# A change to a kernel

A Trainium2 kernel in Tile for eight cores. Each change is traced through the code before it is run; then its result is given, and at the end why.

## The inputs

From the reference program:

~~~python
kernel_name = 'mk_xattn_ffn_d1_seqx_r8_4cc2b4'
~~~

The reference program's inputs, by name, type and shape, before any split over the cores:

~~~text
x: bfloat16 [64, 128, 128]
ctx_1024: bfloat16 [64, 77, 128]
L0_xattn_W_ih: bfloat16 [512, 256]
L0_xattn_W_hh: bfloat16 [512, 128]
L0_xattn_b_ih: bfloat16 [512]
L0_xattn_b_hh: bfloat16 [512]
L0_xattn_Wq: bfloat16 [128, 128]
L0_xattn_Wout: bfloat16 [128, 256]
L0_xattn_b_out: bfloat16 [128]
L0_ffn_gate_w: bfloat16 [8, 128]
L0_ffn_gate_b: bfloat16 [8]
L0_ffn_expert_w: bfloat16 [8, 128, 128]
L0_ffn_expert_b: bfloat16 [8, 128]
~~~

## The kernel

This version passes the check below.

~~~python
from concourse import bass, mybir
from concourse.libnrt import PhysicalAddress, get_dma_mask_from_physical, ultra_logical_to_physical_nc
from concourse.masks import make_identity
BF = mybir.dt.bfloat16
F32 = mybir.dt.float32
I32 = mybir.dt.int32
U32 = mybir.dt.uint32
AF = mybir.ActivationFunctionType
OP = mybir.AluOpType
AX = mybir.AxisListType
ET = mybir.EngineType
NCORE = 8
B = 8
T = 128
D = 128
S = 77
NE = 8
NS = 2
NB = B // NS
NK = 4
HT = T // 2
IBLK = 42
RB = 7
GIDX = (3, 0, 2, 1)
TINY = 2.0 ** -100
TINY_BITS = 27 << 23
SIGN_BIT = -2147483648
SCORE_LIMIT = 64.0
PERIOD = 2491
LAG = 296
FILL = (2119, 1891)
OFF = dict(PA=0, AG=254, AO=315, DS=467, A2=692, DH=883, PK=1132, PW=1240,
           AE=1411, PZ=1666, DR=1818, DSC=2035, A4=2236,
           D2=(980, 1070), DM=(570, 957), DB=(1256, 1326), DC=(1465, 1540), DI=(1665, 2210))
def input_shard_spec():
    r = ("core_a", "core_b", "hbm")
    return {"x": (r, None, None), "ctx_1024": (r, None, None)}
def kernel(tc, ins, outs):
    nc = tc.nc
    x, ctx = ins["x"], ins["ctx_1024"]
    wih, whh = ins["L0_xattn_W_ih"], ins["L0_xattn_W_hh"]
    bih, bhh = ins["L0_xattn_b_ih"], ins["L0_xattn_b_hh"]
    wq, wout, bout = ins["L0_xattn_Wq"], ins["L0_xattn_Wout"], ins["L0_xattn_b_out"]
    gw, gb = ins["L0_ffn_gate_w"], ins["L0_ffn_gate_b"]
    ew, eb = ins["L0_ffn_expert_w"], ins["L0_ffn_expert_b"]
    out = outs[0]
    with tc.sbuf_pool(name="const", bufs=1) as cp:
        x_tok = cp.tile([128, NK, 2, D], BF, name="x_tok")
        ctx_tok = cp.tile([S, B, D], BF, name="ctx_tok")
        wih_n = cp.tile([128, 4, 256], BF, name="wih_n")
        whh_n = cp.tile([128, 4, 128], BF, name="whh_n")
        wq_n = cp.tile([128, 128], BF, name="wq_n")
        wout_n = cp.tile([128, 256], BF, name="wout_n")
        brow = cp.tile([128, 4, 128], BF, name="brow")
        bo_bc = cp.tile([S, 128], BF, name="bo_bc")
        ew_n = cp.tile([128, NE, 128], BF, name="ew_n")
        ebT = cp.tile([128, NE], BF, name="ebT")
        ew_z = cp.tile([128, NE, 128], BF, name="ew_z")
        gw_n = cp.tile([NE, 128], BF, name="gw_n")
        gb_bc = cp.tile([B, NE], BF, name="gb_bc")
        warm = cp.tile([128, 1], F32, name="warm")
        xr = x.rearrange("(k h) (t w) d -> h t k (w d)", h=2, w=2)
        xv = x_tok[:].rearrange("p k w d -> p k (w d)")
        nc.sync.dma_start(out=xv[0:64], in_=xr[0])
        nc.scalar.dma_start(out=xv[64:128], in_=xr[1])
        nc.sync.dma_start(out=wih_n[:], in_=wih.rearrange("(g p) k -> p g k", p=128))
        nc.scalar.dma_start(out=ctx_tok[:], in_=ctx.rearrange("b s c -> s b c"))
        order = tc.manual_schedule(engines={ET.PE, ET.DVE, ET.Pool, ET.Activation})
        order.__enter__()
        nc.gpsimd.memset(brow[:], 0.0)
        nc.sync.dma_start(out=wq_n[:], in_=wq[:, :])
        nc.sync.dma_start(out=wout_n[:], in_=wout[:, :])
        nc.sync.dma_start(out=brow[0:1, :, :], in_=bih.rearrange("(o g n) -> o g n", o=1, g=4))
        nc.sync.dma_start(out=brow[1:2, :, :], in_=bhh.rearrange("(o g n) -> o g n", o=1, g=4))
        nc.sync.dma_start(out=whh_n[:], in_=whh.rearrange("(g p) k -> p g k", p=128))
        nc.sync.dma_start(out=bo_bc[:], in_=bout.rearrange("(o n) -> o n", o=1).to_broadcast((S, 128)))
        nc.sync.dma_start(out=ew_n[:], in_=ew.rearrange("e o d -> o e d"))
        nc.sync.dma_start(out=gw_n[:], in_=gw[:, :])
        nc.sync.dma_start(out=gb_bc[:], in_=gb.rearrange("(o n) -> o n", o=1).to_broadcast((B, NE)))
        nc.sync.dma_start(out=ebT[:], in_=eb.rearrange("e o -> o e"))
        busy = cp.tile([128, 512], BF, name="busy")
        nc.vector.memset(busy[:], 0.0)
        nc.vector.memset(warm[:], 0.0)
        nc.scalar.activation(warm[:], warm[:], AF.Exp)
        ident = cp.tile([128, 128], BF, name="ident")
        make_identity(nc, ident[:])
        ones_w = cp.tile([128, IBLK * NB], BF, name="ones_w")
        nc.vector.memset(ones_w[:], 0.0)
        nc.vector.memset(ones_w[0:2, :], 1.0)
        ones = cp.tile([128, 128], BF, name="ones")
        nc.vector.memset(ones[:], 1.0)
        KT = cp.tile([128, B, 128], BF, name="KT")
        nc.gpsimd.memset(KT[:, :, S:], 0.0)
        V = cp.tile([128, B, 128], BF, name="V")
        nc.gpsimd.memset(V[64:128], 0.0)
        zones = cp.tile([128, 128], BF, name="zones")
        nc.vector.memset(zones[:], 0.0)
        nc.vector.memset(zones[:S, :], 1.0)
        half = cp.tile([128, B], F32, name="half")
        nc.vector.memset(half[:], -0.5)
        TT = [cp.tile([128, NB, 10], F32, name=f"TT{s}") for s in range(NS)]
        RZ = [cp.tile([128, NB, 2], F32, name=f"RZ{s}") for s in range(NS)]
        for s in range(NS):
            nc.gpsimd.memset(TT[s][:], 0.0)
            nc.gpsimd.memset(RZ[s][:], 0.0)
            nc.gpsimd.memset(TT[s][:, :, 2:4], 1.0)
            nc.gpsimd.memset(TT[s][:, :, 6], 1.0 / TINY)
            nc.gpsimd.memset(TT[s][:, :, 8:10], TINY)
        xT = cp.tile([128, B, T], BF, name="xT")
        wx = cp.tile([128, 4, 128], BF, name="wx")
        wa = cp.tile([128, 4, 128], BF, name="wa")
        wh = cp.tile([128, 4, 128], BF, name="wh")
        woc = cp.tile([128, 128], BF, name="woc")
        woh = cp.tile([128, 128], BF, name="woh")
        ctxT = cp.tile([128, B, S], BF, name="ctxT")
        ewT = cp.tile([128, NE, 128], BF, name="ewT")
        gwT = cp.tile([128, NE], F32, name="gwT")
        attnT = cp.tile([128, NK, 2, 2, HT], BF, name="attnT")
        unsafe = cp.tile([1, 1], I32, name="unsafe")
        def ln_stats(src, tag, mid=None):
            st = cp.tile([128, B, 6], F32, name="st" + tag)
            mv = cp.tile([128, B, 2], F32, name="mv" + tag)
            ve = cp.tile([128, B], F32, name="ve" + tag)
            rs = cp.tile([128, B], F32, name="rs" + tag)
            for q in range(2):
                js = range(4 * q, 4 * q + 4)
                cs = slice(4 * q, 4 * q + 4)
                for j in js:
                    nc.vector.bn_stats(out=st[:, j, :], in_=src(j))
                for j in js:
                    nc.vector.bn_aggr(out=mv[:, j, :], in_=st[:, j, :])
                nc.vector.tensor_scalar_add(ve[:, cs], mv[:, cs, 1], 1e-5)
                nc.gpsimd.tensor_tensor(out=rs[:, cs], in0=ve[:, cs], in1=half[:, cs], op=OP.pow)
                if mid and q == 0:
                    mid()
            return mv, rs
        x3 = x_tok[:].rearrange("p k w d -> p (k w) d")
        gpool_cm = tc.psum_pool(name="gp", bufs=1)
        gpool = gpool_cm.__enter__()
        if True:
            GF = [gpool.tile([128, T, NB], F32, name=f"GF{s}") for s in range(NS)]
            GB = [gpool.tile([128, 512], F32, name=f"GI{s}") for s in range(NS)]
            GI = [GB[s][:, 0:IBLK * 3 * NB].rearrange("p (c k b) -> p c k b", k=3, b=NB) for s in range(NS)]
            xp = [GF[s][:].rearrange("p t b -> p (t b)").rearrange("p (j d) -> p j d", d=D) for s in range(NS)]
            def mm(o, l, r, start=False):
                return nc.tensor.matmul(o, l, r, start=start, stop=True, skip_group_check=True)
            def xs(s, t0, n):
                return xT[:, s * NB:(s + 1) * NB, t0:t0 + n].rearrange("p b t -> p t b")
            def refill(s, g, q):
                k = q % 3
                t0 = g * RB
                c0 = t0 % IBLK
                n = min(RB, T - t0)
                dst = GI[s][:, c0:c0 + n, k, :]
                if q < 3:
                    mm(dst, wx[:, GIDX[1 + k], :], xs(s, t0, n), start=(g + q == 0))
                else:
                    mm(dst, brow[:, GIDX[1 + k], :], ones_w[:, 0:n * NB])
            def fill_f(s, q, part):
                dst = GF[s][:, 32 * q:32 * q + 32, :]
                if part == 0:
                    mm(dst, wx[:, GIDX[0], :], xs(s, 32 * q, 32), start=(q == 0))
                else:
                    mm(dst, brow[:, GIDX[0], :], ones_w[:, 0:128])
            with tc.psum_pool(name="pp", bufs=1) as pp:
                pd = pp.tile([128, 512], F32, name="tx")
                for _ in range(9):
                    nc.tensor.matmul(pd[:], busy[:, 0:128], busy[:])
                xh = cp.tile([128, B, D], BF, name="xh")
                mv1, rs1 = ln_stats(lambda j: x3[:, j, :], "a", lambda: nc.vector.tensor_scalar_mul(wih_n[:, 2, :], wih_n[:, 2, :], 2.0))
                pw_ = pp.tile([128, 8, 128], BF, name="tw")
                for g in (0, 1, 3, 2):
                    nc.tensor.transpose(pw_[:, g, :], wih_n[:, g, 0:128], ident[:])
                for g in range(2):
                    nc.tensor.transpose(pw_[:, 4 + g, :], wout_n[:, 128 * g:128 * g + 128], ident[:])
                pc = []
                for h in range(2):
                    p = pp.tile([128, 4, 128], BF, name=f"tc{h}")
                    for i in range(4):
                        nc.tensor.transpose(p[:, i, :S], ctx_tok[:, 4 * h + i, :], ident[:S, :S])
                    pc.append(p)
                nc.scalar.copy(ctxT[:, 0:4, :], pc[0][:, :, :S])
                nc.scalar.copy(wx[:], pw_[:, 0:4, :])
                nc.scalar.copy(ctxT[:, 4:8, :], pc[1][:, :, :S])
                nc.scalar.mul(brow[0:2, 2, :], brow[0:2, 2, :], 2.0)
                def norm_x(s):
                    for j in range(4 * s, 4 * s + 4):
                        nc.vector.tensor_scalar(out=xh[:, j, :], in0=x3[:, j, :], scalar1=mv1[:, j, 0:1],
                                                scalar2=rs1[:, j:j + 1], op0=OP.subtract, op1=OP.mult)
                def norm_t(s):
                    p = pp.tile([128, 4, 128], BF, name="tx")
                    for i in range(4):
                        nc.tensor.transpose(p[:, i, :], xh[:, 4 * s + i, :], ident[:])
                    nc.scalar.copy(xT[:, 4 * s:4 * s + 4, :].rearrange("p (k h) (t w) -> p k w h t", h=2, w=2),
                                   p[:].rearrange("p (k w) (h t) -> p k w h t", k=2, h=2))
                def fill(s):
                    fill_f(s, 0, 0)
                    fill_f(s, 0, 1)
                    for g in range(2):
                        for q in range(6):
                            refill(s, g, q)
                def kmat(h):
                    pk = pp.tile([128, 4, S], F32, name=f"tc{h}")
                    nc.tensor.matmul(pk[:], wq_n[:], ctxT[:, 4 * h:4 * h + 4, :])
                    nc.scalar.mul(KT[:, 4 * h:4 * h + 4, :S], pk[:], 0.5)
                def vmat(h):
                    pv = pp.tile([S, 4, 128], F32, name=f"tc{h}")
                    for i in range(4):
                        nc.tensor.matmul(pv[:, i, :], ctxT[:, 4 * h + i, :], woc[:], start=(i == 0), stop=True, skip_group_check=True)
                    nc.vector.tensor_tensor(out=V[:S, 4 * h:4 * h + 4, :], in0=pv[:], in1=bo_bc[:].unsqueeze(1).to_broadcast((S, 4, 128)), op=OP.add)
                def warmer(n, name):
                    for _ in range(n):
                        nc.tensor.matmul(pp.tile([128, 512], F32, name=name)[:], busy[:, 0:128], busy[:])
                kmat(0)
                norm_x(0)
                norm_t(0)
                nc.vector.tensor_copy(woc[:], pw_[:, 4, :])
                nc.vector.tensor_scalar_mul(whh_n[:, 2, :], whh_n[:, 2, :], 2.0)
                nc.vector.tensor_scalar_mul(woh[:], pw_[:, 5, :], 0.5)
                norm_x(1)
                kmat(1)
                p = pp.tile([128, 8, 128], BF, name="tw")
                for g in range(4):
                    nc.tensor.transpose(p[:, g, :], whh_n[:, g, :], ident[:])
                for g in range(4):
                    nc.tensor.transpose(p[:, 4 + g, :], wih_n[:, g, 128:256], ident[:])
                nc.scalar.mul(wh[:], p[:, 0:4, :], 0.5)
                vmat(0)
                fill(0)
                norm_t(1)
                vmat(1)
                nc.scalar.copy(wa[:], p[:, 4:8, :])
                fill(1)
                rr = cp.tile([128, B, 2, 2], BF, name="rr")
                rm = cp.tile([128, B, 2, 2], BF, name="rm")
                ones8 = cp.tile([B, 128], F32, name="ones8")
                id8 = cp.tile([B, B], F32, name="id8")
                xb = cp.tile([128, B, D], BF, name="xb")
                x2T = cp.tile([128, B, 2, 128], BF, name="x2T")
                nc.gpsimd.memset(rr[:], 0.0)
                nc.gpsimd.memset(rm[:], 0.0)
                nc.gpsimd.memset(ones8[:], 1.0)
                nc.gpsimd.tensor_copy(id8[:], ident[:B, :B])
                nc.gpsimd.memset(x2T[:], 0.0)
                nc.gpsimd.memset(xb[:], 1.0)
                kneg = cp.tile([128, B, S], BF, name="kneg")
                kabs = cp.tile([128, B, S], BF, name="kabs")
                nc.gpsimd.tensor_scalar(out=kneg[:], in0=KT[:, :, :S], scalar1=-1.0, scalar2=0.0, op0=OP.mult, op1=OP.max)
                nc.gpsimd.tensor_scalar(out=kabs[:], in0=KT[:, :, :S], scalar1=0.0, scalar2=None, op0=OP.max)
                nc.gpsimd.tensor_add(kabs[:], kabs[:], kneg[:])
                ksum = cp.tile([1, B, S], F32, name="ksum")
                kmax = cp.tile([1, 1], F32, name="kmax")
                nc.gpsimd.tensor_reduce(out=ksum[:], in_=kabs[:], axis=AX.C, op=OP.add)
                nc.gpsimd.tensor_reduce(out=kmax[:], in_=ksum[:], axis=AX.XYZWC, op=OP.max)
                nc.gpsimd.tensor_scalar(out=unsafe[:], in0=kmax[:], scalar1=SCORE_LIMIT / 2, scalar2=None, op0=OP.is_gt)
                nc.gpsimd.tensor_tensor(out=ew_z[:], in0=ew_n[:], in1=ew_n[:, :, 0:1].to_broadcast((128, NE, 128)), op=OP.subtract)
                nc.gpsimd.tensor_copy(ew_z[:, :, 0:1], ebT[:].unsqueeze(2))
                order.__exit__(None, None, None)
            with tc.psum_pool(name="sp", bufs=1) as sp:
                TF = [cp.tile([128, NB], F32, name=f"TF{s}") for s in range(NS)]
                H = [cp.tile([128, NB], BF, name=f"H{s}") for s in range(NS)]
                EX = [cp.tile([128, NB], BF, name=f"E{s}") for s in range(NS)]
                CZ = [cp.tile([128, NB, 5], F32, name=f"CZ{s}") for s in range(NS)]
                CB = [cp.tile([128, NB], I32, name=f"CB{s}") for s in range(NS)]
                SB = [sp.tile([128, 9, NB], F32, name=f"SB{s}") for s in range(NS)]
                UX = [sp.tile([128, 64], F32, name=f"UB{s}") for s in range(NS)]
                UB = [UX[s][:, 0:4 * NB].rearrange("p (a b) -> p a b", a=4) for s in range(NS)]
                blk = [TT[s][:].rearrange("p j c -> p (j c)").rearrange("p (m w) -> p m w", w=2) for s in range(NS)]
                igf = [TT[s][:, :, 1:10].rearrange("p j (k w) -> p k j w", w=3)[:, :, :, 0] for s in range(NS)]
                cflat = [SB[s][:, 4:9, :].rearrange("p a b -> p (a b)") for s in range(NS)]
                cst = [cflat[s].rearrange("p (j q) -> p j q", q=5)[:, :, 4] for s in range(NS)]
                ug = [UB[s][:, 0:2, :].rearrange("p a b -> p (a b)") for s in range(NS)]
                uv = [ug[s].rearrange("p (j q) -> p j q", q=2) for s in range(NS)]
                yf = [UB[s][:, 2:4, :].rearrange("p a b -> p (a b)") for s in range(NS)]
                yv = [yf[s].rearrange("p (k h q) -> p k h q", q=2, h=2)[:, :, :, 1] for s in range(NS)]
                semA = [tc.alloc_semaphore(f"semA{s}") for s in range(NS)]
                semD = [tc.alloc_semaphore(f"semD{s}") for s in range(NS)]
                semP = [tc.alloc_semaphore(f"semP{s}") for s in range(NS)]
                semE = [tc.alloc_semaphore(f"semE{s}") for s in range(NS)]
                semC = [tc.alloc_semaphore(f"semC{s}") for s in range(NS)]
                semY = [tc.alloc_semaphore(f"semY{s}") for s in range(NS)]
                cnt = {}
                def inc(ins, sem, key):
                    ins.then_inc(sem, 1)
                    cnt[id(sem)] = cnt.get(id(sem), 0) + 1
                    cnt[key] = cnt[id(sem)]
                def wt(ins, sem, key):
                    return ins.wait_op(sem, cnt[key], "sem-ge")
                def at(j):
                    return attnT[:, j // 2, j % 2, :, :].rearrange("p h t -> p (h t)")
                st2 = cp.tile([128, B, 6], F32, name="st2")
                mv2 = cp.tile([128, B, 2], F32, name="mv2")
                ve2 = cp.tile([128, B], F32, name="ve2")
                rs2 = cp.tile([128, B], F32, name="rs2")
                def stats2(q):
                    js = range(4 * q, 4 * q + 4)
                    ops = [nc.vector.bn_stats(out=st2[:, j, :], in_=xp[j // 4][:, j % 4, :]) for j in js]
                    ops += [nc.vector.bn_aggr(out=mv2[:, j, :], in_=st2[:, j, :]) for j in js]
                    ops.append(nc.vector.tensor_scalar_add(ve2[:, 4 * q:4 * q + 4], mv2[:, 4 * q:4 * q + 4, 1], 1e-5))
                    return ops
                def gi(s, t):
                    return GI[s][:, t % IBLK, :, :]
                def two(ap):
                    return ap.rearrange("p (k h) -> p k h", h=2)
                def stage(name, s, t):
                    h = H[s]
                    A, Dv, Pe = semA[s], semD[s], semP[s]
                    key = (name, s, t)
                    if name == "PA":
                        if t:
                            i3 = gi(s, t)
                            a = attnT[:, 2 * s:2 * s + 2, (t - 1) % 2, :, (t - 1) // 2]
                            for k in range(3):
                                i = mm(two(i3[:, k, :]), wa[:, GIDX[1 + k], :], a)
                                if k == 0:
                                    wt(i, A, ("A4", s, t - 1))
                            inc(i, Pe, key)
                            i = mm(two(GF[s][:, t, :]), wa[:, GIDX[0], :], a)
                            inc(i, Pe, ("PAO", s, t))
                    elif name == "AG":
                        i = nc.scalar.activation(igf[s], gi(s, t), AF.Tanh, scale=0.5)
                        if t:
                            wt(i, Pe, ("PA", s, t))
                        inc(i, semC[s], key)
                    elif name == "AO":
                        i = nc.scalar.activation(TF[s][:], GF[s][:, t, :], AF.Tanh, scale=0.5)
                        if t:
                            wt(i, Pe, ("PAO", s, t))
                        inc(i, A, key)
                    elif name == "DS":
                        i = nc.vector.tensor_tensor_scan(out=cflat[s], data0=blk[s][:, :, 0], data1=blk[s][:, :, 1],
                                                         initial=0.0, op0=OP.mult, op1=OP.add)
                        i.wait_op(semC[s], 2 * t + 1, "sem-ge")
                        inc(i, Dv, key)
                    elif name == "D2":
                        if t + 1 < T:
                            i = nc.vector.tensor_tensor_scan(out=CZ[s][:].rearrange("p j q -> p (j q)"), data0=blk[s][:, :, 0], data1=blk[s][:, :, 1],
                                                             initial=0.0, op0=OP.mult, op1=OP.add)
                            inc(i, semE[s], key)
                    elif name == "DB":
                        if t + 1 < T:
                            i = nc.vector.tensor_scalar(out=CB[s][:], in0=CZ[s][:, :, 4].bitcast(I32), scalar1=SIGN_BIT, scalar2=TINY_BITS,
                                                        op0=OP.bitwise_and, op1=OP.bitwise_or)
                            wt(i, semE[s], ("D2", s, t))
                            inc(i, semE[s], key)
                    elif name == "DC":
                        if t + 1 < T:
                            i = nc.vector.scalar_tensor_tensor(out=TT[s][:, :, 8:10], in0=CZ[s][:, :, 4:5].to_broadcast((128, NB, 2)), scalar=0.5,
                                                               in1=CB[s][:].bitcast(F32).unsqueeze(2).to_broadcast((128, NB, 2)), op0=OP.mult, op1=OP.add)
                            wt(i, semE[s], ("DB", s, t))
                            inc(i, semE[s], key)
                    elif name == "DI":
                        if t + 1 < T:
                            i = nc.vector.reciprocal(out=TT[s][:, :, 6], in_=TT[s][:, :, 8])
                            wt(i, semE[s], ("DC", s, t))
                            inc(i, semC[s], key)
                    elif name == "DM":
                        if t + IBLK < T:
                            nc.vector.memset(gi(s, t), 0.0)
                    elif name == "A2":
                        i = nc.scalar.activation(SB[s][:, 2, :], cst[s], AF.Tanh, scale=0.5)
                        wt(i, Dv, ("DS", s, t))
                        inc(i, A, key)
                    elif name == "DH":
                        i = nc.vector.scalar_tensor_tensor(out=h[:], in0=TF[s][:], scalar=1.0, in1=SB[s][:, 2, :], op0=OP.add, op1=OP.mult)
                        wt(i, A, ("A2", s, t))
                        inc(i, Dv, key)
                    elif name == "PK":
                        for j in range(NB):
                            i = mm(SB[s][:, 0, j:j + 1], KT[:, s * NB + j, :], h[:, j:j + 1], start=(j == 0))
                            if j == 0:
                                wt(i, Dv, ("DH", s, t))
                        inc(i, Pe, key)
                    elif name == "PW":
                        mm(uv[s][:, :, 1], woh[:], h[:], start=True)
                        if t + 1 < T:
                            i3 = gi(s, t + 1)
                            mm(GF[s][:, t + 1, :], wh[:, GIDX[0], :], h[:])
                            for k in range(3):
                                mm(i3[:, k, :], wh[:, GIDX[1 + k], :], h[:])
                    elif name == "AE":
                        i = nc.scalar.activation(EX[s][:], SB[s][:, 0, :], AF.Exp)
                        wt(i, Pe, ("PK", s, t))
                        inc(i, A, key)
                    elif name == "PZ":
                        i = mm(SB[s][:, 1, :], zones[:], EX[s][:])
                        wt(i, A, ("AE", s, t))
                        inc(i, Pe, ("PZZ", s, t))
                        for j in range(NB):
                            i = mm(uv[s][:, j, 0:1], V[:, s * NB + j, :], EX[s][:, j:j + 1])
                        inc(i, semY[s], key)
                    elif name == "DR":
                        i = nc.vector.reciprocal(out=RZ[s][:, :, 1], in_=SB[s][:, 1, :])
                        wt(i, Pe, ("PZZ", s, t))
                        inc(i, semY[s], key)
                    elif name == "DSC":
                        i = nc.vector.tensor_tensor_scan(out=yf[s], data0=RZ[s][:].rearrange("p a b -> p (a b)"), data1=ug[s],
                                                         initial=0.0, op0=OP.mult, op1=OP.add)
                        i.wait_op(semY[s], 2 * (t + 1), "sem-ge")
                        inc(i, Dv, key)
                    elif name == "A4":
                        i = nc.scalar.activation(attnT[:, 2 * s:2 * s + 2, t % 2, :, t // 2], yv[s], AF.Tanh)
                        wt(i, Dv, ("DSC", s, t))
                        inc(i, A, key)
                ev = []
                for t in range(T):
                    for s in range(NS):
                        for k, o in OFF.items():
                            ev.append((t * PERIOD + (o[s] if isinstance(o, tuple) else s * LAG + o), k, s, t))
                for s in range(NS):
                    early = [("FI", (s, g), q) for g in range(2, IBLK // RB) for q in range(6)]
                    early += [("FF", (s, q), part) for q in range(1, 4) for part in range(2)]
                    for n, e in enumerate(early):
                        ev.append(((1 + n) * PERIOD + s * LAG + FILL[s],) + e)
                    for g in range(IBLK // RB, (T + RB - 1) // RB):
                        for q in range(6):
                            ev.append(((g * RB - IBLK + RB + 2 + q) * PERIOD + s * LAG + FILL[s], "FI", (s, g), q))
                last = (T - 1) * PERIOD
                ev.append((last + 1819, "X0", 0, 0))
                ev.append((last + 2570, "XA", 0, 0))
                ev.append((last + LAG + 1819, "X0", 1, 0))
                ev.sort(key=lambda e: e[0])
                done = {}
                every_tile = []
                with tc.tile_critical(name="recurrence", done=done):
                    for _, k, a_, b_ in ev:
                        if k == "FI":
                            refill(a_[0], a_[1], b_)
                        elif k == "FF":
                            fill_f(a_[0], a_[1], b_)
                        elif k == "X0":
                            inc(mm(xp[a_], ident[:], x_tok[:, 2 * a_:2 * a_ + 2, :, :], start=True), semP[1], ("X0", a_))
                        elif k == "XA":
                            for j in range(4):
                                i = mm(xp[0][:, j, :], at(j), ident[:])
                                if j == 0:
                                    wt(i, semA[0], ("A4", 0, T - 1))
                            inc(i, semP[1], ("XA", 0))
                        else:
                            stage(k, a_, b_)
                    for s in range(NS):
                        every_tile += [attnT, TT[s], TF[s], CB[s], CZ[s], EX[s], SB[s], UX[s], GF[s], H[s], RZ[s], GB[s]]
                    done[(semP[1], cnt[id(semP[1])])] = [GF[0], GF[1], x_tok, ident]
                    every_tile += [KT, zones, wa, xT, wx, brow, ones_w, wh, woh, V]
                    done[(semA[1], cnt[id(semA[1])])] = every_tile
        redo = nc.values_load(unsafe[0:1, 0:1], min_val=0, max_val=1)
        with tc.If(redo > 0):
            with tc.psum_pool(name="rp", bufs=1) as rp:
                hs = cp.tile([128, B], BF, name="hs")
                ats = cp.tile([128, B], BF, name="ats")
                cs = cp.tile([128, B], F32, name="cs")
                identf = cp.tile([128, 128], F32, name="identf")
                nc.vector.tensor_copy(identf[:], ident[:])
                nc.vector.memset(hs[:], 0.0)
                nc.vector.memset(ats[:], 0.0)
                nc.vector.memset(cs[:], 0.0)
                tg = cp.tile([128, 4, B], F32, name="tg")
                p1 = cp.tile([128, B], F32, name="p1")
                p2 = cp.tile([128, B], F32, name="p2")
                tcs = cp.tile([128, B], F32, name="tcs")
                scs = cp.tile([128, B], F32, name="scs")
                nm = cp.tile([B, 1], F32, name="nm")
                exs = cp.tile([B, S], F32, name="exs")
                zs = cp.tile([B, 1], F32, name="zs")
                rzs = cp.tile([B, 1], F32, name="rzs")
                als = cp.tile([B, 128], BF, name="als")
                alT = cp.tile([128, B], BF, name="alT")
                nc.vector.memset(als[:], 0.0)
                with tc.For_i(0, HT) as t2:
                    for w in range(2):
                        xt = cp.tile([128, B, 1], BF, name="xts")
                        nc.vector.tensor_copy(xt[:], xT[:].rearrange("p b (t w) -> p b t w", w=2)[:, :, bass.ds(t2, 1), w])
                        gp = rp.tile([128, 4, B], F32, name="rgp")
                        for k in range(4):
                            o = gp[:, k, :]
                            nc.tensor.matmul(o, wx[:, k, :], xt[:, :, 0], start=(k == 0), stop=False, skip_group_check=True)
                            nc.tensor.matmul(o, brow[:, k, :], ones_w[:, 0:B], start=False, stop=False, skip_group_check=True)
                            nc.tensor.matmul(o, wh[:, k, :], hs[:], start=False, stop=False, skip_group_check=True)
                            nc.tensor.matmul(o, wa[:, k, :], ats[:], start=False, stop=True, skip_group_check=True)
                        nc.scalar.activation(tg[:], gp[:], AF.Tanh, scale=0.5)
                        nc.vector.scalar_tensor_tensor(out=p1[:], in0=tg[:, 1, :], scalar=1.0, in1=cs[:], op0=OP.add, op1=OP.mult)
                        nc.vector.scalar_tensor_tensor(out=p2[:], in0=tg[:, 0, :], scalar=1.0, in1=tg[:, 2, :], op0=OP.add, op1=OP.mult)
                        nc.vector.tensor_add(p1[:], p1[:], p2[:])
                        nc.vector.tensor_scalar_mul(cs[:], p1[:], 0.5)
                        nc.scalar.activation(tcs[:], cs[:], AF.Tanh)
                        nc.vector.scalar_tensor_tensor(out=hs[:], in0=tg[:, 3, :], scalar=1.0, in1=tcs[:], op0=OP.add, op1=OP.mult)
                        sy = rp.tile([128, 2, B], F32, name="scp")
                        scp = sy[:, 0, :]
                        for b in range(B):
                            nc.tensor.matmul(scp[:, b:b + 1], KT[:, b, :], hs[:, b:b + 1], start=(b == 0), stop=True, skip_group_check=True)
                        nc.vector.tensor_copy(scs[:], scp)
                        sct = rp.tile([B, 128], F32, name="sct")
                        nc.tensor.transpose(sct[:], scs[:], identf[:])
                        nc.vector.reduce_max(out=nm[:], in_=sct[:, 0:S], axis=AX.X)
                        nc.vector.tensor_scalar_mul(nm[:], nm[:], -1.0)
                        nc.scalar.activation(exs[:], sct[:, 0:S], AF.Exp, bias=nm[:, 0:1])
                        nc.vector.reduce_sum(out=zs[:], in_=exs[:], axis=AX.X)
                        nc.vector.reciprocal(out=rzs[:], in_=zs[:])
                        nc.vector.tensor_scalar_mul(als[:, 0:S], exs[:], rzs[:, 0:1])
                        alp = rp.tile([128, B], BF, name="alp")
                        nc.tensor.transpose(alp[:], als[:], ident[:B, :B])
                        nc.vector.tensor_copy(alT[:], alp[:])
                        yps = sy[:, 1, :]
                        nc.tensor.matmul(yps, woh[:], hs[:], start=True, stop=False, skip_group_check=True)
                        for b in range(B):
                            nc.tensor.matmul(yps[:, b:b + 1], V[:, b, :], alT[:, b:b + 1], start=False, stop=True, skip_group_check=True)
                        nc.scalar.activation(ats[:], yps, AF.Tanh)
                        nc.scalar.copy(attnT[:, :, w, :, bass.ds(t2, 1)], ats[:].rearrange("p (k h o) -> p k h o", h=2, o=1))
                mm(xp[0], ident[:], x_tok[:, 0:2, :, :], start=True)
                for j in range(4):
                    mm(xp[0][:, j, :], at(j), ident[:])
        with tc.psum_pool(name="fp", bufs=1) as fp:
            atok = cp.tile([128, B, D], BF, name="atok")
            nc.scalar.activation(warm[:], attnT[:, 3, 1, 1, HT - 1:HT], AF.Gelu)
            def xj(j):
                return xp[j // 4][:, j % 4, :]
            tail = tc.manual_schedule(engines={ET.DVE, ET.PE, ET.Activation})
            tail.__enter__()
            stats2(0)
            nc.gpsimd.tensor_tensor(out=rs2[:, 0:4], in0=ve2[:, 0:4], in1=half[:, 0:4], op=OP.pow)
            for j in range(4, B):
                mm(xj(j), at(j), ident[:])
            stats2(1)
            nc.gpsimd.tensor_tensor(out=rs2[:, 4:8], in0=ve2[:, 4:8], in1=half[:, 4:8], op=OP.pow)
            for q in range(2):
                p = fp.tile([128, 5, 128], BF, name=f"ft{q}")
                for i in range(4):
                    nc.tensor.transpose(p[:, i, :], at(4 * q + i), ident[:])
                if q == 0:
                    nc.tensor.transpose(p[:, 4, :NE], gw_n[:, :], ident[:NE, :NE])
                nc.scalar.copy(atok[:, 4 * q:4 * q + 4, :], p[:, 0:4, :])
                if q == 0:
                    nc.scalar.mul(gwT[:], p[:, 4, :NE], 1.0 / T)
            te = fp.tile([128, 8, 128], BF, name="ft2")
            for e in range(NE):
                nc.tensor.transpose(te[:, e, :], ew_z[:, e, :], ident[:])
            nc.scalar.copy(ewT[:], te[:])
            def warmer(n):
                p = fp.tile([128, 512], F32, name="ft0")
                for _ in range(n):
                    nc.tensor.matmul(p[:], busy[:, 0:128], busy[:])
            warmer(5)
            nmr = cp.tile([128, B], F32, name="nmr")
            rh = cp.tile([128, B], BF, name="rh")
            nh = cp.tile([128, B], BF, name="nh")
            nc.vector.scalar_tensor_tensor(out=nmr[:], in0=mv2[:, :, 0], scalar=-1.0, in1=rs2[:], op0=OP.mult, op1=OP.mult)
            nc.vector.tensor_copy(rh[:], rs2[:])
            nc.gpsimd.tensor_copy(nh[:], nmr[:])
            for h in range(2):
                pr = slice(64 * h, 64 * h + 64)
                nc.vector.tensor_copy(rr[pr, :, h, 0], rh[pr, :])
                nc.vector.tensor_sub(rr[pr, :, h, 1], rs2[pr, :], rh[pr, :])
                nc.gpsimd.tensor_copy(rm[pr, :, h, 0], nh[pr, :])
                nc.gpsimd.tensor_sub(rm[pr, :, h, 1], nmr[pr, :], nh[pr, :])
            gl = fp.tile([128, 256], F32, name="gl")
            pl = gl[:, 0:16].rearrange("p (k h q) -> p k h q", k=NK, h=2)
            for j in range(B):
                nc.tensor.matmul(pl[:, j // 2, :, :], x3[:, j, :], rr[:, j, :, :], start=(j == 0), stop=False, skip_group_check=True)
                nc.tensor.matmul(pl[:, j // 2, :, :], atok[:, j, :], rr[:, j, :, :], start=False, stop=False, skip_group_check=True)
            for j in range(B):
                nc.tensor.matmul(pl[:, j // 2, :, :], ones[:], rm[:, j, :, :], start=False, stop=True, skip_group_check=True)
            xps = [fp.tile([128, 4, 128], BF, name=f"ft{1 + q}") for q in range(2)]
            def norm2(j):
                if 4 <= j < 7:
                    nc.vector.tensor_scalar(out=xb[:, j, 1:], in0=xj(j)[:, 1:], scalar1=rs2[:, j:j + 1], scalar2=nmr[:, j:j + 1],
                                            op0=OP.mult, op1=OP.add)
                else:
                    nc.scalar.activation(xb[:, j, 1:], xj(j)[:, 1:], AF.Identity, bias=nmr[:, j:j + 1], scale=rs2[:, j:j + 1])
            def turn2(j):
                nc.tensor.transpose(xps[j // 4][:, j % 4, :], xb[:, j, :], ident[:])
            def take2(q):
                for h in range(2):
                    nc.scalar.copy(x2T[:, 4 * q:4 * q + 4, h, 64 * h:64 * h + 64], xps[q][:, :, 64 * h:64 * h + 64])
            for j in (4, 5, 6, 0, 1, 2, 3, 7):
                norm2(j)
            for j in (0, 1, 2):
                turn2(j)
            pooled = cp.tile([128, B], F32, name="pooled")
            nc.vector.reduce_sum(out=pooled[:], in_=gl[:, 0:16].rearrange("p (b q) -> p b q", q=2), axis=AX.X)
            lp = gl[0:B, 32:32 + NE]
            nc.tensor.matmul(lp, pooled[:], gwT[:], start=False, stop=True, skip_group_check=True)
            for j in (3, 4, 5, 6, 7):
                turn2(j)
            take2(0)
            take2(1)
            warmer(1)
            lg = cp.tile([B, NE], F32, name="lg")
            nc.vector.tensor_tensor(out=lg[:], in0=lp, in1=gb_bc[:], op=OP.add)
            top = cp.tile([B, 8], F32, name="top")
            idx = cp.tile([B, 8], U32, name="idx")
            rt = cp.tile([B, 4], F32, name="rt")
            rx = cp.tile([B, B, 4], F32, name="rx")
            sel = cp.tile([1, B, 2], I32, name="sel")
            tied = cp.tile([1, 1], I32, name="tied")
            thd = cp.tile([128, NK], F32, name="thd")
            gt = cp.tile([128, NK, 2], F32, name="gt")
            nc.vector.max(out=top[:], in_=lg[:])
            nc.vector.max_index(out=idx[:], in_max=top[:], in_values=lg[:])
            nc.vector.tensor_tensor(out=rt[:, 2:3], in0=top[:, 2:3], in1=top[:, 1:2], op=OP.is_ge)
            nc.vector.tensor_sub(rt[:, 3:4], top[:, 0:1], top[:, 1:2])
            nc.vector.tensor_copy(rt[:, 0:2], idx[:, 0:2])
            def spread(dst, v, n):
                nc.vector.tensor_tensor(out=dst, in0=id8[:].unsqueeze(2).to_broadcast((B, B, n)),
                                        in1=v.unsqueeze(1).to_broadcast((B, B, n)), op=OP.mult)
            spread(rx[:], rt[:], 4)
            rp_ = gl[:, 64:64 + 4 * B].rearrange("p (b q) -> p b q", q=4)
            nc.tensor.matmul(rp_, ones8[:], rx[:], start=False, stop=True, skip_group_check=True)
            warmer(2)
            nc.vector.tensor_copy(sel[:], rp_[0:1, :, 0:2])
            nc.vector.reduce_max(out=tied[:], in_=rp_[0:1, :, 2], axis=AX.X)
            rk = rp_.rearrange("p (k h) q -> p k h q", h=2)
            for h in range(2):
                pr = slice(64 * h, 64 * h + 64)
                nc.scalar.activation(thd[pr, :], rk[pr, :, h, 3], AF.Tanh, scale=0.5)
            for i in range(2):
                nc.vector.tensor_scalar(out=gt[:, :, i], in0=thd[:], scalar1=0.5 - i, scalar2=0.5, op0=OP.mult, op1=OP.add)
            fin = cp.tile([128, NK, 2, D], BF, name="fin")
            every = [cp.tile([128, NCORE, 2 * D], BF, name=f"every{k}") for k in range(NK)]
            _, picks = nc.values_load_multi_w_load_instructions(sel[:].rearrange("o b i -> o (b i)"), engines=[ET.PE], min_val=0, max_val=NE - 1,
                                                                skip_runtime_bounds_check_because="max_index gives a position below NE")
            yps = {}
            def experts(k):
                yp = GB[k % 2][:].rearrange("p (w i d) -> p w i d", w=2, i=2)
                for h in range(2):
                    for i in range(2):
                        w_ = ewT[:, bass.ds(picks[(2 * k + h) * 2 + i], 1), :]
                        for w in range(2):
                            nc.tensor.matmul(yp[:, w, i, :], x2T[:, 2 * k + w, h, :], w_, start=(w + h + i == 0), stop=(h == 1), skip_group_check=True)
                yps[k] = yp
            experts(0)
            experts(1)
            tail.__exit__(None, None, None)
            t0 = nc.values_load(tied[0:1, 0:1], min_val=0, max_val=1)
            with tc.If(t0 > 0):
                gex = cp.tile([B, NE], F32, name="gex")
                gat = cp.tile([B, NE], F32, name="gat")
                gsum = cp.tile([B, 1], F32, name="gsum")
                gsx = cp.tile([B, B, NE], F32, name="gsx")
                gab = cp.tile([128, NK, NE], F32, name="gab")
                nc.vector.tensor_tensor(out=gex[:], in0=lg[:], in1=top[:, 0:1].to_broadcast((B, NE)), op=OP.subtract)
                nc.scalar.activation(gex[:], gex[:], AF.Tanh, scale=0.5)
                nc.vector.tensor_scalar(out=gat[:], in0=gex[:], scalar1=-1.0, scalar2=1.0, op0=OP.mult, op1=OP.add)
                nc.vector.reciprocal(out=gat[:], in_=gat[:])
                nc.vector.scalar_tensor_tensor(out=gex[:], in0=gex[:], scalar=1.0, in1=gat[:], op0=OP.add, op1=OP.mult)
                nc.vector.tensor_tensor(out=gat[:], in0=lg[:], in1=top[:, 1:2].to_broadcast((B, NE)), op=OP.is_ge)
                nc.vector.tensor_mul(gat[:], gat[:], gex[:])
                nc.vector.reduce_sum(out=gsum[:], in_=gat[:], axis=AX.X)
                nc.vector.reciprocal(out=gsum[:], in_=gsum[:])
                nc.vector.tensor_scalar_mul(gat[:], gat[:], gsum[:, 0:1])
                spread(gsx[:], gat[:], NE)
                gp_ = gl[:, 128:128 + B * NE].rearrange("p (k h e) -> p k h e", k=NK, h=2)
                nc.tensor.matmul(gl[:, 128:128 + B * NE], ones8[:], gsx[:], start=False, stop=True, skip_group_check=True)
                for h in range(2):
                    pr = slice(64 * h, 64 * h + 64)
                    nc.vector.tensor_copy(gab[pr], gp_[pr, :, h, :])
                nc.vector.memset(gt[:], 0.0)
                for j in range(B):
                    for e0 in (0, 4):
                        yd = fp.tile([128, 4, 128], F32, name="ft0")
                        nc.tensor.matmul(yd[:], x2T[:, j, 0, :], ewT[:, e0:e0 + 4, :], start=True, stop=False)
                        nc.tensor.matmul(yd[:], x2T[:, j, 1, :], ewT[:, e0:e0 + 4, :], start=False, stop=True)
                        yg = cp.tile([128, 4, 128], F32, name="ygd")
                        nc.scalar.activation(yg[:], yd[:], AF.Gelu)
                        for e in range(4):
                            nc.vector.scalar_tensor_tensor(out=xj(j), in0=yg[:, e, :], scalar=gab[:, j // 2, e0 + e:e0 + e + 1],
                                                           in1=xj(j), op0=OP.mult, op1=OP.add)
            for k in range(NK):
                if k > 1:
                    experts(k)
                yp = yps[k]
                if k == 0:
                    tail = tc.manual_schedule(engines={ET.DVE, ET.PE})
                    tail.__enter__()
                yg = cp.tile([128, 2, 2, 128], F32, name=f"yg{k}")
                yu = cp.tile([128, 2, 128], F32, name=f"yu{k}")
                xk = xp[k // 2][:, 2 * (k % 2):2 * (k % 2) + 2, :]
                nc.scalar.activation(yg[:], yp, AF.Gelu)
                nc.vector.scalar_tensor_tensor(out=yu[:], in0=yg[:, :, 0, :], scalar=gt[:, k, 0:1], in1=xk, op0=OP.mult, op1=OP.add)
                nc.vector.scalar_tensor_tensor(out=fin[:, k, :, :], in0=yg[:, :, 1, :], scalar=gt[:, k, 1:2], in1=yu[:], op0=OP.mult, op1=OP.add)
            tail.__exit__(None, None, None)
            ov = out[:, :, :].flatten().rearrange("(r k p f) -> k p r f", r=NCORE, k=NK, p=128)
            with tc.collective(replica_groups=[list(range(8))], shared_outs=[e[:] for e in every], sems=NK) as cc:
                for arm in tc.SwitchCoreId([ET.Pool, ET.SP, ET.Activation], n=512):
                    rank = arm.logical % NCORE
                    phys = [8 * arm.pa.host_device_id + ultra_logical_to_physical_nc(arm.node_id_4, arm.pa.host_device_id, r) for r in range(NCORE)]
                    root = PhysicalAddress.from_phys(phys[0], node_id=arm.pa.node_id)
                    assert root.to_logical() == arm.logical - rank and phys[rank] == arm.pa.phys
                    if rank:
                        mask = get_dma_mask_from_physical(arm.pa.phys, root.phys)
                        for k in range(NK):
                            cc.remote_dma(every[k][:, rank, :], fin[:, k, :, :].rearrange("p w d -> p (w d)"), remote_sem=cc.sems[k],
                                          pid=root.pnc, routing_id=root.rid, dma_engine_mask=mask)
                    else:
                        cc.wait_entry_barrier(synchronizes=[e[:] for e in every])
                        for k in range(NK):
                            nc.sync.dma_start(out=ov[k][:, 0], in_=fin[:, k, :, :].rearrange("p w d -> p (w d)"))
                        for k in range(NK):
                            total = 0
                            for r in range(1, NCORE):
                                total += bin(get_dma_mask_from_physical(phys[r], root.phys)).count("1")
                            cc.wait_inc(cc.sems[k], total, acquire=[every[k][:]])
                            nc.scalar.dma_start(out=ov[k][:, 1:], in_=every[k][:, 1:])
        gpool_cm.__exit__(None, None, None)
~~~

## The check

Each version is built for the chip and then run in the instruction-level simulator with its race detector on. The run must end, and the outputs must be finite and agree with the reference within bounds. A version can fail by a data race, a semaphore race, a deadlock, NaN or inf, wrong values, a read of memory that it has not written, or a refusal by the build. The simulator fills memory that was never written with NaN and refuses most reads of bytes that still belong to an earlier tile. Tile gives a tile its slot at its first write; tiles of one tag take their slots in the order in which the code first writes them, while other ready work may be reordered; a deadlock over slots is found when the kernel is built. The race detector takes semaphore waits and drains, with what follows from them, as order. Queue order serves between TensorE's matmuls and transposes, except in the row-tile case below; on another engine it does not order a compute instruction's write after an earlier compute instruction's read, whatever the distance. It also counts as data races, when nothing orders them, two engines on one PSUM bank and 32-partition quadrant, reads included; two matmuls from different row tiles of one tiling mode into one bank and quadrant; and two Pool instructions in which different Q7 cores both read or both write the same 16 partitions, the cores being counted from each operand's start partition. A wait on an engine's compute instruction covers its earlier compute instructions. Most reads of SBUF or PSUM bytes last written under another tensor's name are refused, padding included.

## Change 1, to the kernel above

~~~diff
--- before.py
+++ after.py
@@ -396,7 +396,7 @@
                     elif name == "DSC":
                         i = nc.vector.tensor_tensor_scan(out=yf[s], data0=RZ[s][:].rearrange("p a b -> p (a b)"), data1=ug[s],
                                                          initial=0.0, op0=OP.mult, op1=OP.add)
-                        i.wait_op(semY[s], 2 * (t + 1), "sem-ge")
+                        i.wait_op(semY[s], 2 * t + 1, "sem-ge")
                         inc(i, Dv, key)
                     elif name == "A4":
                         i = nc.scalar.activation(attnT[:, 2 * s:2 * s + 2, t % 2, :, t // 2], yv[s], AF.Tanh)
~~~

### Trace

1. The diff has one hunk, in stage "DSC". The wait on `semY[s]` before the vector scan drops from `2 * (t + 1)` to `2 * t + 1`. The scan reads `RZ[s]` in SBUF and `ug[s]`, which is `UB[s][:, 0:2, :]` in the PSUM tile `UX[s]`, and writes `yf[s]`, which is `UB[s][:, 2:4, :]` of the same tile. No shape, pool tag or increment changes.

2. Who increments `semY[s]`: "PZ" ends with `inc(i, semY[s], key)` on the last of the four V matmuls (TensorE), and "DR" does `inc(i, semY[s], key)` on the reciprocal that writes `RZ[s][:, :, 1]` (VectorE). That is two per step t. Before step t the count is 2t at most, and after both it is 2t+2. At t=0 the old wait is 2 and the new one 1; at t=64, 130 against 129; at t=127, 256 against 255.

3. Can the count reach 2t+1 with only one of the two of step t? The order within a step: the PZ group issues `mm(SB[s][:, 1, :], zones[:], EX[s][:])` with increment PZZ on `semP`, then four matmuls into `uv[s][:, j, 0:1]` with the semY increment on the last. DR waits for PZZ only, so DR may run while the V matmuls are in flight, or after them. Either increment can come first, so value 2t+1 can be met by DR alone or by PZ alone.

4. Case PZ first: the count is 2t+1 through the matmul, and DR of step t is not complete. DR precedes DSC on the VectorE queue (offsets 1818 and 2035 for the same stream). The Trainium skill's page on VectorE states that a same-engine read after write without a semaphore reads stale data, so queue order does not stand in for completion. DSC reads `RZ[s][:, :, 1]` written by DR, with events of the other stream possibly between them. The check takes waits and drains as order, so that edge is lacking.

5. Case DR first: the count is 2t+1 through DR, and the V matmuls may be unfinished. DR's own wait covers PZZ, a matmul before the V matmuls; a wait on it covers only earlier TensorE instructions. DSC then reads `ug[s]`, with the V sums incomplete, and VectorE touches the same bank as TensorE writes. Does anything else order it? DSC has only this wait. VectorE instructions between DR and DSC: DR of s=0 sits at 1818. With s=1 the offset is LAG more, so 296 + 1818 = 2114. DI at 1665 and 2210, DC at 1465 and 1540, DM at 570 and 957 and DH at 883 and 1179 carry no wait on `semY`. For s=1, DSC is at 2331, with DI of s=1 at 2210 between; its wait is on semE. None of these reach PZ's last matmul.

6. Could another VectorE wait cover the V matmuls of stream 0 through a later TensorE increment? Between 1818 and 2035 on the vector queue for stream 0 nothing else appears: the previous step's stream-1 offsets wrap below zero for this step (DSC of s=1 at 2331 falls before the next period's 2491). The s=1 "PZ" is at 1962, and its PZZ is waited by DR of s=1 at 2114, after DSC of s=0. So stream 0 has no covering wait. For s=1, DSC at 2331 follows DR of s=1 at 2114, whose PZZ precedes the V matmuls of that stream.

7. Is the wait itself a semaphore race? At value 2t+1 the two increments, one from TensorE and one from VectorE, are not ordered with each other: PZ's last matmul and DR both follow PZZ only. The wait can therefore be met by either. In the passing code, 2t+2 needs both, so no ambiguity exists there: the next step's PZ depends on A4 to DH order through later steps. With 2t+1 the wait is satisfied by different, unordered increments, which is a semaphore race. The AG/DI pair on `semC` waits at 2t+1 as well, but there the count is 2t from AG and DI of earlier steps plus the AG of step t: AG(0) gives 1, DI(0) and AG(1) give 3, so that form needs all increments to date. The changed line copies that form onto a semaphore with a different count.

8. Do values stay finite otherwise? Timing in the simulator would probably have both finished, since DSC follows DR by about 217 units, so neither a hang nor NaN is due. The last step's count still reaches 256, above 255.

9. Weighing: the wait meets one of two unordered increments, from two engines, on every step from t=0. The ambiguity of the semaphore is at the wait itself, before the scan's accesses to `UX[s]` and `RZ[s]`, which are in turn unordered with one producer. The forecast is a semaphore race found first at DSC of step 0, with a data race on the same instruction as the close alternative.

Verdict before the run: it fails with a semaphore race (chance of passing: 3 in 100).

### Result

The version failed with a semaphore race.

~~~text
concourse.bass_interp.WorkerRaceCondition: Worker process crashed during simulation: 1 (exit code 1), 2 (exit code 1), 3 (exit code 1), 5 (exit code 1), 6 (exit code 1), 7 (exit code 1), 8 (exit code 1)
Worker 1 raised bass_rust.SemaphoreRace: DVE (I-422) waits for semaphore $111 semY0 >= 1, which can be met by PE (I-414) (incremented it to 1) and also by DVE (I-416) (incremented it to 2): on hardware the wait may pass after either.
(The other workers' errors are in this exception's `raised`, and on stderr.)
~~~

## Trying a fix

Steps 3 and 7 found it: at t=0, DSC (DVE I-422) waits for semY0 >= 1, which the last V matmul (PE I-414) or DR (DVE I-416) can meet. The kept `2 * t + 1` needs DR(t) alone as that count, with DR behind the V matmuls.

~~~diff
--- before.py
+++ after.py
@@ -386,8 +386,7 @@
                         i = mm(SB[s][:, 1, :], zones[:], EX[s][:])
                         wt(i, A, ("AE", s, t))
-                        inc(i, Pe, ("PZZ", s, t))
                         for j in range(NB):
                             i = mm(uv[s][:, j, 0:1], V[:, s * NB + j, :], EX[s][:, j:j + 1])
-                        inc(i, semY[s], key)
+                        inc(i, Pe, ("PZZ", s, t))
                     elif name == "DR":
                         i = nc.vector.reciprocal(out=RZ[s][:, :, 1], in_=SB[s][:, 1, :])
@@ -398,8 +397,8 @@
                                                          initial=0.0, op0=OP.mult, op1=OP.add)
                         i.wait_op(semY[s], 2 * t + 1, "sem-ge")
-                        inc(i, Dv, key)
+                        inc(i, semY[s], key)
                     elif name == "A4":
                         i = nc.scalar.activation(attnT[:, 2 * s:2 * s + 2, t % 2, :, t // 2], yv[s], AF.Tanh)
-                        wt(i, Dv, ("DSC", s, t))
+                        wt(i, semY[s], ("DSC", s, t))
                         inc(i, A, key)
                 ev = []
~~~

DR(t) now waits for the last V matmul and raises `semY[s]` to 2t+1; DSC(t) raises it to 2t+2, for which A4(t) waits. DR(t+1) comes after A4(t) through PA, PK, AE and PZ, so each wait has one possible set of increments. `semP` keeps its totals and `semY` still ends at 256. The remaining risk is an order that some access took from DSC's former increment of `semD`; the later DH and A4 waits appear to cover it. Chance of passing: 93 in 100.

The patched version passed the check.

The run confirms that the kept `2 * t + 1` now has one possible set of increments; the patched version was not run on a chip. The patch cures the fault. It gives up the overlap of the reciprocal in "DR" with the V matmuls, and it moves DSC's increment from `semD` to `semY`. The two hunks ran only together, so neither is proven alone. No other printed wait needs the same repair.

## Why change 1 failed

The rule that decides the case comes from the message: a wait must not be meetable by either of two unordered increments. Before the change, the threshold of 2t+2 needed both. On a chip the scan could read unfinished V sums in a bank that TensorE is writing, a collision by the Trainium skill's PSUM page, or, by its VectorE page, a stale `RZ[s]`. Neither was run on a chip.

The trace in hindsight. The forecast was right, by the real cause; steps 3 and 7 decided it.

Step 5's opening "VectorE instructions between DR and DSC" is loose: of those listed only DI of s=1 at 2210 lies between a DR and the DSC of its stream, and for stream 0 nothing does, as step 6 says. This does not touch the conclusion.

The data race of steps 4 and 5 was not reported. The patched version removes it with the count kept at 2t+1: DR waits for the last V matmul, so DR's increment stands for both producers.

To carry over. When a wait's threshold is lowered on a semaphore that unordered instructions increment, check whether different sets of increments can reach the new count, and which operand each increment was guarding.
